# A change to a kernel

A Trainium2 kernel in raw Bass. Each change is traced through the code before it is run; then its result is given, and at the end why.

## The inputs

The reference program's inputs, by name, type and shape:

~~~text
x: float32 [8, 256, 1024]
itok_B_0_23: int32 [8]
itok_B_6_15: int32 [8]
L0_cond_W: float32 [1024, 1024]
L0_cond_b: float32 [1024]
L0_cond_lora_As: float32 [32, 1024, 16]
L0_cond_lora_Bs: float32 [32, 16, 1024]
L1_cond_base_weight: float32 [1024, 1024]
L1_cond_base_bias: float32 [1024]
L1_cond_lora_A_w: float32 [32, 16, 1024]
L1_cond_lora_B_w: float32 [32, 1024, 16]
~~~

## The kernel

This version passes the check below. Parts that the changes do not touch are left out, as marked.

~~~python
from contextlib import ExitStack
import concourse.bass as bass
from concourse import mybir
F32 = mybir.dt.float32
F32R = mybir.dt.float32r
I32 = mybir.dt.int32
ALU = mybir.AluOpType
P = 128
HALF = 512
WARM = 8
DMA = 16
KH = 4
GROUP = 2
UNIT = {"u12": 0, "u11": 1, "v21": 2, "v22": 3, "v11": 4, "u21": 5, "u22": 6, "v12": 8,
        "us4": 0, "us3": 1, "us2": 1, "vt2": 4, "us1": 5, "vt3": 8, "vt1": 8, "vt4": 2,
        "m1": 7, "d11": 9, "t2": 0, "t3": 1, "t1": 2, "t4": 1}
SLOT = {"u11": 0, "v11": 1, "u12": 2, "v21": 3, "us3": 4, "vt3": 5, "us4": 0, "v22": 2, "us2": 4, "vt2": 0,
        "us1": 1, "u22": 3, "vt1": 5, "vt4": 2, "d11": 0, "t3": 4, "t2": 5, "d21": 1, "t1": 3, "t4": 2, "d22": 6}
REST = ("12", "21", "22")
PARTS = {"u11": KH, "v11": KH, "u12": 2, "v21": 2, "d21": KH, "d22": KH}
A11, A21, A12, A22, S1, S2, S3, S4 = range(8)
B11, B21, B22, T1, T2, T3, T4 = range(7)
def lora_pair(nc, xT, U11, V11, W0, W1T, A0, B0T, A1T, B1, b0, b1, idx0, idx1, out):
    B, _, _, QW = xT.shape
    TILES = 4
    CT = P // TILES
    assert U11.shape[0] == W0.shape[1] * GROUP == KH
    KT = 2 * KH
    D = KT * P
    QUAD = KH * HALF
    T = 2 * P
    NH = D // W0.shape[4]
    RK = A0.shape[-1]
    SLOTS = A0.shape[0]
    BR = B * RK
    assert BR == P and 2 * RK == CT and NH == 2 and QW == KH * P == HALF
    STACK = 6 * RK + 2
    ORDER_M7 = (1, 2, 3, 0)
    ORDER_M6 = (2, 3, 0, 1)
    ORDER_LAST = (3, 1, 2, 0)
    with ExitStack() as ctx:
        def sb(name, shape, dt):
            return ctx.enter_context(nc.sbuf_tensor(name, shape, dt))
        def sem(name):
            return ctx.enter_context(nc.semaphore(name))
# ... lines 46 to 50 left out
        with nc.sbuf_tensor("raw_a", [P, 4, QUAD], F32) as raw_a:
# ... lines 52 to 54 left out
        with nc.sbuf_tensor("raw_b", [P, 6, QUAD], F32) as raw_b:
# ... lines 56 to 61 left out
        with nc.sbuf_tensor("factor_sums", [P, 2, HALF], F32) as factor_sums:
# ... lines 63 to 65 left out
        c_rows = sb("c_rows", [P, D], F32R)
# ... lines 67 to 74 left out
        rb_dram = nc.dram_tensor("rb_rows", (B, STACK, D), F32, kind="Internal").ap()
        t_dram = nc.dram_tensor("t_sums", (BR, 1), F32, kind="Internal").ap()
# ... lines 77 to 82 left out
        rb = [rb_hl[0:STACK, s, :] for s in range(2)]
# ... lines 84 to 89 left out
        CW = HALF
        c_hl = [c_rows[0:NH * CT, part * CW:(part + 1) * CW] for part in range(2)]
        gt_raw = g_all[:, KH:KT, :].rearrange("p k n -> p (k n)")
        def raw(name):
            at = UNIT[name]
            return raw_a[:, at, :] if at < 4 else raw_b[:, at - 4, :]
        def raw_k(name, k, n=1):
            return raw(name)[:, k * HALF:(k + n) * HALF]
        def op(name, part):
            return ops[:, SLOT[name], part, :]
        def op_k(name, part, k, n=1):
            return op(name, part)[:, k * HALF:(k + n) * HALF]
        def d22(part, k):
            return late[:, 4 + part, k * HALF:(k + 1) * HALF]
        def t_op(t, part, k):
            if t == B22:
                return d22(part, k)
            return op_k({B11: "d11", B21: "d21", T1: "t1", T2: "t2", T3: "t3", T4: "t4"}[t], part, k)
        xr = [raw(q).rearrange("p (j n) -> p j n", j=4) for q in ("v22", "t1")]
        def x_op(j, part):
            return late[:, part if j <= A22 else 2 + part, (j % 4) * HALF:(j % 4 + 1) * HALF]
        stage_q = raw_a[:, 0:2, :].rearrange("p s (k n) -> p (s k) n", n=HALF)
        p1_c = [rows[:, 2, :], stage_q[:, 4, :]]
        c11 = [rows[:, 3, :], stage_q[:, 5, :]]
        u2 = [stage_q[:, 0, :], stage_q[:, 6, :]]
        u3 = [stage_q[:, 1, :], stage_q[:, 7, :]]
        u4 = [stage_q[:, 2, :], stage_q[:, 3, :]]
        c21, c22, c12 = u2, u3, u4
        s_raw = {S1: rows[:, 0, :], S2: rows[:, 1, :], S3: aa_room[:, HALF:2 * HALF], S4: rows[:, 0, :]}
        def x_raw(j, b):
            return xr[b % 2][:, j, :] if j <= A22 else s_raw[j]
        banks = [ctx.enter_context(nc.psum_tensor(f"bank{i}", [P, HALF], F32)) for i in range(8)]
        a_banks, b_banks = banks[0:KH], banks[KH:2 * KH]
        LAST = (banks[0], banks[1])
        X, Z, Y, V, W = (banks[i] for i in (4, 5, 3, 2, 0))
        warm_set = sem("warm_set")
        landed = {q: sem(f"landed_{q}") for q in ("u12", "u21", "u22", "v12", "v21", "v22")}
        first_landed = {q: [sem(f"landed_{q}_{g}") for g in range(KH)] for q in ("u11", "v11")}
        lora_landed = sem("lora_landed")
        b0t_landed = sem("b0t_landed")
        b1_landed = sem("b1_landed")
        idx_landed = sem("idx_landed")
        b0_landed = sem("b0_landed")
        bias1_landed = sem("bias1_landed")
        x_landed = [[sem(f"x_landed{s}{h}") for h in range(NH)] for s in range(2)]
        a0_landed = [sem(f"a0_landed{s}") for s in range(2)]
        r_bounced = sem("r_bounced")
        b1_bounced = sem("b1_bounced")
        bounced = sem("bounced")
        rb_landed = [sem(f"rb_landed{s}") for s in range(2)]
        stored = {q: sem(f"stored_{q}") for q in ("c11", "c12", "c21", "c22")}
        last_stored = [sem(f"last_stored{n}") for n in range(2)]
        ident_made = sem("ident_made")
        masks_made = sem("masks_made")
        bias_zeroed = sem("bias_zeroed")
        diag_added = sem("diag_added")
        diag_v22 = sem("diag_v22")
        diag_u22 = sem("diag_u22")
        summed = {q: sem(f"summed_{q}") for q in ("us1", "us2", "us3", "us4", "vt1", "vt2", "vt3", "vt4",
                                                  "t1", "t2", "t4")}
        hi = [sem(f"hi_of_place{s}") for s in range(7)]
        lo = [sem(f"lo_of_place{s}") for s in range(7)]
        m_done = {n: sem(f"m{n}_done") for n in range(1, 8)}
        m1_kept = sem("m1_kept")
        d11_kept = sem("d11_kept")
        e1_made = sem("e1_made")
        e1_put = sem("e1_put")
        e_put = sem("e_put")
        t3_kept = sem("t3_kept")
        lora_hi = sem("lora_hi")
# ... lines 160 to 189 left out
        op_lo = [sem(f"op_lo{j}") for j in range(8)]
        s_made = {j: sem(f"s_made{j}") for j in (S1, S2, S3, S4)}
        h_summed = sem("h_summed")
        h_moved = sem("h_moved")
        h_added = sem("h_added")
        h_hi = sem("h_hi")
        h_ready = sem("h_ready")
        p_done = [sem(f"p_done{n}") for n in range(8)]
        z_full = sem("z_full")
        kept = {u: sem(f"kept_{u}") for u in ("p1", "u2", "u3", "u4")}
        made = {q: sem(f"made_{q}") for q in ("c11", "c12", "c21", "c22")}
        block = ctx.enter_context(nc.Block())
        LAST_USE = {A11: 1, A12: 2, S4: 3, A22: 4, S1: 5, S2: 6, S3: 7}
        def filled(q, n):
            ahead = list(SLOT)[:list(SLOT).index(q)]
            return n + sum(PARTS.get(p, 1) for p in ahead if SLOT[p] == SLOT[q])
        def words(v):
            return v.bitcast(F32)
        @block.sync
        def _(sp):
            def load_x(b):
                if b == 1:
                    sp.wait_ge(lo[SLOT["t1"]], filled("t1", 1))
                if b >= 2:
                    for j in (A11, A12, A22):
                        sp.wait_ge(op_lo[j], b - 1)
                    for s in (S1, S2, S3, S4):
                        sp.wait_ge(s_made[s], b - 1)
                    sp.wait_ge(h_summed, b - 1)
                for h in range(NH):
                    sp.dma_start(xr[b % 2][:, 2 * h:2 * h + 2, :], xT[b, :, 2 * h:2 * h + 2, :]
                                 ).then_inc(x_landed[b % 2][h], DMA)
            def load_rb(b):
                if b >= 2:
                    sp.wait_ge(p_done[3], b - 1)
                    sp.wait_ge(p_done[4], b - 1)
                    sp.wait_ge(p_done[2], b - 1)
                    sp.wait_ge(z_full, b - 1)
                sp.dma_start(words(rb[b % 2]), rb_dram[b, :, :]).then_inc(rb_landed[b % 2], DMA)
            def store(b, q, h, name, tile):
                sp.wait_ge(made[name], b + 1)
                if b >= 1:
                    sp.wait_ge(stored[name], b * DMA)
                sp.dma_start(out[b * T + q * P:b * T + (q + 1) * P, h * HALF:(h + 1) * HALF], tile[b % 2]
                             ).then_inc(stored[name], DMA)
            for k in range(KH):
                for q, src in (("u11", U11), ("v11", V11)):
                    sp.dma_start(raw_k(q, k), src[k, :, :]).then_inc(first_landed[q][k], DMA)
            for q in ("u12", "v21", "u21", "v22", "v12", "u22"):
                src = W0 if q[0] == "u" else W1T
                sp.dma_start(raw(q).rearrange("p (g n) -> p g n", n=GROUP * HALF),
                             src[REST.index(q[1:]), :, :, :, :].rearrange("g p k n -> p g (k n)")
                             ).then_inc(landed[q], DMA)
            sp.wait_ge(bias_zeroed, 1)
            sp.dma_start(bias_sum[0:1, :], b1).then_inc(bias1_landed, DMA)
            sp.wait_ge(t_summed, 1)
            sp.dma_start(t_dram, t_sum[:, :]).then_inc(t_bounced, DMA)
            sp.wait_ge(t_zeroed, 1)
            sp.wait_ge(t_bounced, DMA)
            sp.dma_start(t_cols[RK:2 * RK, :], t_dram.rearrange("(b r) o -> r (b o)", r=RK),
                         allow_slow_non_contiguous=True).then_inc(t_landed, DMA)
            def bounce(n, src, done):
                for g, part in enumerate((0, 1, 0)):
                    at = (2 * g + n) * RK
                    sp.dma_start(rb_dram[:, at:at + RK, :], words(src[:, part, :])).then_inc(done, DMA)
            sp.wait_ge(b1_split, 2)
            bounce(1, b1_hl, b1_bounced)
# ... lines 257 to 262 left out
            sp.wait_ge(c_split, 2)
            for part in range(2):
                for j in range(NH):
                    sp.dma_start(rb_dram[:, 6 * RK + part, j * CW:(j + 1) * CW],
                                 words(c_hl[part][j * CT:j * CT + B, :])).then_inc(bounced, DMA)
            sp.wait_ge(r_bounced, 3 * DMA)
            sp.wait_ge(b1_bounced, 3 * DMA)
            sp.wait_ge(bounced, 2 * NH * DMA)
            sp.wait_ge(gt_summed, 2)
            for b in range(2):
                load_rb(b)
            for b in range(B):
                if b + 2 < B:
                    load_x(b + 2)
                if b == 0:
                    load_x(1)
                if 2 <= b + 1 < B:
                    load_rb(b + 1)
                store(b, 0, 0, "c11", c11)
                store(b, 1, 0, "c21", c21)
                store(b, 1, 1, "c22", c22)
                if b + 1 < B:
                    store(b, 0, 1, "c12", c12)
            for n in range(2):
                at = n * HALF // 2
                sp.wait_ge(made["c12"], B + n)
                sp.dma_start(out[(B - 1) * T:(B - 1) * T + P, HALF + at:HALF + at + HALF // 2],
                             c12[(B - 1) % 2][:, at:at + HALF // 2]).then_inc(last_stored[n], DMA)
            for q in ("c11", "c21", "c22"):
                sp.wait_ge(stored[q], B * DMA)
            sp.wait_ge(stored["c12"], (B - 1) * DMA)
            for n in range(2):
                sp.wait_ge(last_stored[n], DMA)
        @block.gpsimd
        def _(pool):
            nc.gpsimd.memset(ident[:, :], 0.0).then_inc(ident_made, 1)
            pool.wait_ge(ident_made, 1)
            nc.gpsimd.affine_select(out=ident[:, :], in_=ident[:, :], compare_op=ALU.not_equal, fill=1.0, base=0,
                                    pattern=[[-1, P]], channel_multiplier=1).then_inc(ident_made, 1)
            nc.gpsimd.memset(ones_b[:, :], 1.0)
            nc.gpsimd.memset(same_batch[:, :, :], 1.0).then_inc(masks_made, 1)
            pool.wait_ge(masks_made, 1)
            nc.gpsimd.affine_select(out=same_batch[:, :, :], in_=same_batch[:, :, :], compare_op=ALU.is_ge, fill=0.0,
                                    base=0, pattern=[[-RK, B], [0, RK]], channel_multiplier=1).then_inc(masks_made, 1)
            pool.wait_ge(masks_made, 2)
            nc.gpsimd.affine_select(out=same_batch[:, :, :], in_=same_batch[:, :, :], compare_op=ALU.is_ge, fill=0.0,
                                    base=RK - 1, pattern=[[RK, B], [0, RK]], channel_multiplier=-1
                                    ).then_inc(masks_made, 1)
            def adapter(b):
                return pool.value_load(idx[0:1, bass.ds(b, 1)], min_val=0, max_val=SLOTS - 1)
            pool.wait_ge(idx_landed, 2 * DMA)
            with pool.Fori(0, B) as b:
                i1 = adapter(b + B)
                pool.dma_start(a1_raw[:, bass.ds(b * BR, BR)],
                               A1T[bass.ds(i1, 1), :, :, :].rearrange("s p k r -> p (s k r)")).then_inc(lora_landed, DMA)
            with pool.Fori(0, B) as b:
                i0 = adapter(b)
                pool.dma_start(b0t_raw[:, bass.ds(b * BR, BR)],
                               B0T[bass.ds(i0, 1), :, :, :].rearrange("s p k r -> p (s k r)")).then_inc(b0t_landed, DMA)
            def load_a0(b):
                i0 = adapter(b)
                if b >= 2:
                    pool.wait_ge(aa_ready, 2 * (b - 1))
                pool.dma_start(a0_raw[:, b % 2, :], A0[bass.ds(i0, 1), :, :, :].rearrange("s p k r -> p (s k r)")
                               ).then_inc(a0_landed[b % 2], DMA)
            load_a0(0)
            load_a0(1)
            pool.wait_ge(lora_lo, 3)
            pool.wait_ge(b_sum_made, 1)
            for b in range(B):
                i1 = adapter(B + b)
                pool.dma_start(b1_raw[b * RK:(b + 1) * RK, :],
                               B1[bass.ds(i1, 1), :, :].rearrange("s r n -> (s r) n")).then_inc(b1_landed, DMA)
            pool.wait_ge(masks_made, 3)
            pool.wait_ge(r_passed, NH)
            for s in range(2):
                if s:
                    pool.wait_ge(ones_set, s)
                nc.gpsimd.memset(h_stack[s][6 * RK:6 * RK + 2, :].bitcast(F32), 1.0).then_inc(ones_set, 1)
            for b in range(2, B):
                load_a0(b)
        @block.scalar
        def _(act):
            def high_first(k):
                for n, q in enumerate(("u11", "v11")):
                    act.wait_ge(diag_added, 2 * k + n + 1)
                    nc.scalar.copy(op_k(q, 0, k), raw_k(q, k)).then_inc(hi[SLOT[q]], 1)
            def high_half(q, k):
                act.wait_ge(landed[q], DMA)
                nc.scalar.copy(op_k(q, 0, k, 2), raw_k(q, k, 2)).then_inc(hi[SLOT[q]], 1)
            def high(q):
                nc.scalar.copy(op(q, 0), raw(q)).then_inc(hi[SLOT[q]], 1)
            def high_factors(n):
                src, to, landed = ((a1_raw, a1, lora_landed), (b0t_raw, b0w, b0t_landed))[n]
                act.wait_ge(landed, B * DMA)
                nc.scalar.copy(to[:, :, 0:BR].rearrange("p k (b r) -> p b k r", b=B),
                               src.rearrange("p (b k r) -> p b k r", b=B, k=KT)).then_inc(lora_hi, 1)
                if n == 1:
                    act.wait_ge(b0_landed, DMA)
                    nc.scalar.copy(b0w[:, :, 2 * BR], b0_raw[:, :]).then_inc(lora_hi, 1)
            def gt_copy(h):
                act.wait_ge(gt_summed, h + 1)
                if h == 0:
                    act.wait_ge(lora_lo, 1)
                    act.wait_ge(a_diff_made, 1)
                else:
                    act.wait_ge(g_turned, 1)
                nc.scalar.copy(gt_raw, b_banks[0][:, :]).then_inc(gt_copied, 1)
            def st_copy():
                act.wait_ge(st_summed, 1)
                nc.scalar.copy(scratch[:, 0:2 * BR + 2], a_banks[1][:, 0:2 * BR + 2]).then_inc(st_copied, 1)
            def put_e1(m):
                nc.scalar.copy(a_banks[m][:, :], raw_k("m1", m)).then_inc(e1_put, 1)
            def put_e(m):
                act.wait_ge(m_done[6], ORDER_M6.index(m) + 1)
                act.wait_ge(t3_kept, KH)
                if m == 0:
                    act.wait_ge(gt_copied, 2)
                nc.scalar.copy(b_banks[m][:, :], a_banks[m][:, :]).then_inc(e_put, 1)
            def high_r(h):
                act.wait_ge(r_summed, h + 1)
                nc.scalar.mul(r_hl[:, 0, h * HALF:(h + 1) * HALF], a_banks[h][:, :], 2.0).then_inc(r_hi, 1)
            def high_x(j, b):
                if j <= A22:
                    act.wait_ge(x_landed[b % 2][j // 2], (b // 2 + 1) * DMA)
                else:
                    act.wait_ge(s_made[j], b + 1)
                if b >= 1:
                    act.wait_ge(p_done[LAST_USE[j]], b)
                nc.scalar.copy(x_op(j, 0), x_raw(j, b)).then_inc(op_hi[j], 1)
            def keep_p1(b):
                act.wait_ge(p_done[1], b + 1)
                if b == 1:
                    act.wait_ge(lo[SLOT["t4"]], filled("t4", 1))
                if b >= 2:
                    act.wait_ge(kept["u2"], b - 1)
                    act.wait_ge(kept["u3"], b - 1)
                nc.scalar.copy(p1_c[b % 2], X[:, :]).then_inc(kept["p1"], 1)
            def put_c11(b):
                act.wait_ge(p_done[2], b + 1)
                if b >= 2:
                    act.wait_ge(stored["c11"], (b - 1) * DMA)
                nc.scalar.copy(c11[b % 2], X[:, :]).then_inc(made["c11"], 1)
            act.dma_start(idx[0:1, B:2 * B], idx1).then_inc(idx_landed, DMA)
            act.dma_start(idx[0:1, 0:B], idx0).then_inc(idx_landed, DMA)
            act.dma_start(b0_raw[:, :], b0).then_inc(b0_landed, DMA)
            for k in range(KH):
                high_first(k)
            high_half("u12", 0)
            high_half("u12", 2)
            for m in range(KH):
                if m == 1:
                    high_half("v21", 0)
                act.wait_ge(m_done[1], m + 1)
                nc.scalar.copy(raw_k("m1", m), a_banks[m][:, :]).then_inc(m1_kept, 1)
            high_half("v21", 2)
            act.wait_ge(summed["us3"], 1)
            high("us3")
            high_factors(0)
            act.wait_ge(summed["vt3"], 1)
            high("vt3")
            for m in range(KH):
                act.wait_ge(m_done[2], m + 1)
                nc.scalar.copy(raw_k("d11", m), a_banks[m][:, :]).then_inc(d11_kept, 1)
            gt_copy(0)
            act.wait_ge(summed["us4"], 1)
# ... lines 429 to 435 left out
            act.wait_ge(b_sum_made, 1)
            nc.scalar.copy(b_sums[:, :, 0:BR].rearrange("p k (b r) -> p b k r", b=B),
                           b_sum_raw.rearrange("p (b k r) -> p b k r", b=B, k=KH)).then_inc(b_sum_hi, 1)
            act.wait_ge(e1_made, KH)
# ... lines 440 to 443 left out
            for n, m in enumerate(ORDER_M7):
                act.wait_ge(m_done[3], n + 1)
                nc.scalar.copy(raw_k("t3", m), b_banks[m][:, :]).then_inc(t3_kept, 1)
            act.wait_ge(summed["vt2"], 1)
            high("vt2")
# ... lines 449 to 452 left out
            act.wait_ge(b1_landed, B * DMA)
            nc.scalar.copy(b1_hl[:, 0, :], b1_raw).then_inc(b1_split, 1)
            act.wait_ge(st_step, 2)
            nc.scalar.copy(s_hl[:, 0, :], s_t).then_inc(st_step, 1)
            act.wait_ge(r_passed, 1)
            act.wait_ge(diag_u22, KH)
# ... lines 459 to 475 left out
            act.wait_ge(c_summed, 1)
            nc.scalar.copy(c_hl[0], b_banks[2][0:NH * CT, :]).then_inc(c_split, 1)
            act.wait_ge(c_split, 2)
            put_e(2)
# ... lines 480 to 485 left out
            def high_d22(n):
                act.wait_ge(m_done[5], n + 1)
                nc.scalar.copy(d22(0, ORDER_LAST[n]), b_banks[ORDER_LAST[n]][:, :]).then_inc(hi[SLOT["d22"]], 1)
            def high_d21(n):
                act.wait_ge(m_done[4], n + 1)
                nc.scalar.copy(op_k("d21", 0, ORDER_LAST[n]), a_banks[ORDER_LAST[n]][:, :]).then_inc(hi[SLOT["d21"]], 1)
            act.wait_ge(lo[SLOT["vt1"]], filled("vt1", 1))
            act.wait_ge(summed["t2"], 1)
# ... lines 494 to 512 left out
            for j in (A12, S2, S1, A22):
                high_x(j, 1)
            for b in range(1, B):
                if b == 1:
                    for j in (S3, S4):
                        high_x(j, 1)
                else:
                    high_x(S4, b)
                keep_p1(b)
                if b + 1 < B:
                    high_x(A11, b + 1)
                    high_x(S2, b + 1)
                put_c11(b)
                if b + 1 < B:
                    high_x(A12, b + 1)
                    high_x(S1, b + 1)
                    high_x(S3, b + 1)
                    high_x(A22, b + 1)
        @block.vector
        def _(dve):
            def add_diagonal(q, added):
                dve.wait_ge(landed[q], DMA)
                for k in range(KH):
                    at = k * HALF + k * P
                    nc.vector.tensor_tensor(raw(q)[:, at:at + P], raw(q)[:, at:at + P], ident[:, :], ALU.add
                                            ).then_inc(added, 1)
                dve.wait_ge(added, KH)
            def diagonal(k):
                for q in ("u11", "v11"):
                    dve.wait_ge(first_landed[q][k], DMA)
                    if k == 0 and q == "u11":
                        dve.wait_ge(ident_made, 2)
                    block_k = raw_k(q, k)[:, k * P:(k + 1) * P]
                    nc.vector.tensor_tensor(block_k, block_k, ident[:, :], ALU.add).then_inc(diag_added, 1)
            def low_first(k):
                for q in ("u11", "v11"):
                    dve.wait_ge(hi[SLOT[q]], filled(q, k + 1))
                    nc.vector.tensor_tensor(op_k(q, 1, k), raw_k(q, k), op_k(q, 0, k), ALU.subtract
                                            ).then_inc(lo[SLOT[q]], 1)
            def low_half(q, k):
                dve.wait_ge(hi[SLOT[q]], filled(q, k // 2 + 1))
                nc.vector.tensor_tensor(op_k(q, 1, k, 2), raw_k(q, k, 2), op_k(q, 0, k, 2), ALU.subtract
                                        ).then_inc(lo[SLOT[q]], 1)
            def low(q):
                dve.wait_ge(hi[SLOT[q]], filled(q, 1))
                nc.vector.tensor_tensor(op(q, 1), raw(q), op(q, 0), ALU.subtract).then_inc(lo[SLOT[q]], 1)
            def combine(q, left, right, how):
                nc.vector.tensor_tensor(raw(q), raw(left), raw(right), how).then_inc(summed[q], 1)
            def low_factors(n):
                src, to = ((a1_raw, a1), (b0t_raw, b0w))[n]
                dve.wait_ge(lora_hi, n + 1)
                nc.vector.tensor_tensor(to[:, :, BR:2 * BR].rearrange("p k (b r) -> p b k r", b=B),
                                        src.rearrange("p (b k r) -> p b k r", b=B, k=KT),
                                        to[:, :, 0:BR].rearrange("p k (b r) -> p b k r", b=B),
                                        ALU.subtract).then_inc(lora_lo, 1)
                if n == 1:
                    dve.wait_ge(lora_hi, 3)
                    nc.vector.tensor_tensor(b0w[:, :, 2 * BR + 1], b0_raw[:, :], b0w[:, :, 2 * BR],
                                            ALU.subtract).then_inc(lora_lo, 1)
            def halves(v):
                v = v.rearrange("p (b k r) -> p b k r", b=B, k=KT)
                return v[:, :, 0:KH, :], v[:, :, KH:KT, :]
            def g_copy(h):
                dve.wait_ge(g_turned, h + 1)
                nc.vector.tensor_copy(g_all[:, h * KH:(h + 1) * KH, :].rearrange("p k n -> p (k n)"),
                                      (a_banks[0], b_banks[3])[h][:, :]).then_inc(g_made, 1)
            def make_e1(n):
                m = ORDER_M7[n]
                dve.wait_ge(m_done[7], n + 1)
                nc.vector.tensor_tensor(raw_k("m1", m), b_banks[m][:, :], raw_k("m1", m), ALU.add
                                        ).then_inc(e1_made, 1)
            def bias_add(n, q, k, h, column):
                cols = slice(h * HALF, (h + 1) * HALF)
                if n >= 2:
                    dve.wait_ge(bias_step, n - 1)
                nc.vector.scalar_tensor_tensor(out=bias_sum[:, cols], in0=raw_k(q, k), scalar=column,
                                               in1=bias_sum[:, cols], op0=ALU.mult, op1=ALU.add
                                               ).then_inc(bias_step, 1)
            def bias_first(k):
                bias_add(2 * k, "v11", k, 0, b0_raw[:, k:k + 1])
                bias_add(2 * k + 1, "vt3", k, 1, b0_raw[:, k:k + 1])
            def bias_last(k):
                bias_add(2 * KH + 2 * k, "v21", k, 0, b0_raw[:, KH + k:KH + k + 1])
                bias_add(2 * KH + 2 * k + 1, "v22", k, 1, b0_sum[:, k:k + 1])
            def low_r(h):
                cols = slice(h * HALF, (h + 1) * HALF)
                dve.wait_ge(r_hi, h + 1)
                nc.vector.scalar_tensor_tensor(out=r_hl[:, 1, cols], in0=a_banks[h][:, :], scalar=2.0,
                                               in1=r_hl[:, 0, cols], op0=ALU.mult, op1=ALU.subtract
                                               ).then_inc(r_lo, 1)
            def low_d22(n):
                m = ORDER_LAST[n]
                dve.wait_ge(hi[SLOT["d22"]], filled("d22", n + 1))
                nc.vector.tensor_tensor(d22(1, m), b_banks[m][:, :], d22(0, m), ALU.subtract).then_inc(lo[SLOT["d22"]], 1)
                nc.vector.tensor_tensor(raw_k("t1", m), b_banks[m][:, :], raw_k("t2", m), ALU.subtract
                                        ).then_inc(summed["t1"], 1)
            def low_d21(n):
                m = ORDER_LAST[n]
                dve.wait_ge(hi[SLOT["d21"]], filled("d21", n + 1))
                nc.vector.tensor_tensor(op_k("d21", 1, m), a_banks[m][:, :], op_k("d21", 0, m), ALU.subtract
                                        ).then_inc(lo[SLOT["d21"]], 1)
                nc.vector.tensor_tensor(raw_k("t4", m), a_banks[m][:, :], raw_k("t2", m), ALU.subtract
                                        ).then_inc(summed["t4"], 1)
            def low_x(j, b):
                dve.wait_ge(op_hi[j], b + 1)
                nc.vector.tensor_tensor(x_op(j, 1), x_raw(j, b), x_op(j, 0), ALU.subtract).then_inc(op_lo[j], 1)
            def x_here(j, b):
                dve.wait_ge(x_landed[b % 2][j // 2], (b // 2 + 1) * DMA)
            def sum_s1(b):
                x_here(A21, b)
                x_here(A22, b)
                if b >= 1:
                    dve.wait_ge(op_lo[S4], b)
                nc.vector.tensor_tensor(s_raw[S1], x_raw(A21, b), x_raw(A22, b), ALU.add).then_inc(s_made[S1], 1)
            def sum_s2(b):
                x_here(A11, b)
                if b >= 1:
                    dve.wait_ge(op_lo[S2], b)
                dve.wait_ge(s_made[S1], b + 1)
                nc.vector.tensor_tensor(s_raw[S2], s_raw[S1], x_raw(A11, b), ALU.subtract).then_inc(s_made[S2], 1)
            def sum_s3(b):
                x_here(A21, b)
                if b == 0:
                    dve.wait_ge(b_sum_lo, 1)
                else:
                    dve.wait_ge(op_lo[S3], b)
                nc.vector.tensor_tensor(s_raw[S3], x_raw(A11, b), x_raw(A21, b), ALU.subtract).then_inc(s_made[S3], 1)
            def sum_s4(b):
                x_here(A12, b)
                dve.wait_ge(op_lo[S1], b + 1)
                dve.wait_ge(s_made[S2], b + 1)
                nc.vector.tensor_tensor(s_raw[S4], x_raw(A12, b), s_raw[S2], ALU.subtract).then_inc(s_made[S4], 1)
            def factors(b):
                s = b % 2
                dve.wait_ge(a0_landed[s], (b // 2 + 1) * DMA)
                dve.wait_ge(g_made, NH)
                if b == 0:
                    dve.wait_ge(a_diff_lo, 1)
                if b >= 2:
                    dve.wait_ge(h_summed, b - 1)
                nc.vector.tensor_copy(aa[:, s, :, 0:RK], a0_raw[:, s, :].rearrange("p (k r) -> p k r", k=KT)
                                      ).then_inc(aa_ready, 1)
                nc.vector.tensor_copy(aa[:, s, :, RK:2 * RK], g_all[:, :, b * RK:(b + 1) * RK]).then_inc(aa_ready, 1)
            def stack_h(b):
# ... lines 657 to 662 left out
                for j in range(2, TILES):
                    dve.wait_ge(h_moved, b * (TILES - 1) + j - 1)
                    nc.vector.tensor_tensor(h_tmp, bank[j * CT:(j + 1) * CT, 0:T], h_tmp, ALU.add).then_inc(h_moved, 1)
                dve.wait_ge(h_moved, (b + 1) * (TILES - 1))
                if b == 0:
                    dve.wait_ge(t_landed, DMA)
                nc.vector.scalar_tensor_tensor(out=h_sum[:, :], in0=bank[0:CT, 0:T], scalar=t_cols[:, b:b + 1],
                                               in1=h_tmp, op0=ALU.add, op1=ALU.add).then_inc(h_added, 1)
                dve.wait_ge(h_added, b + 1)
                if b >= 2:
                    dve.wait_ge(p_done[2], b - 1)
                    dve.wait_ge(p_done[3], b - 1)
                    dve.wait_ge(p_done[4], b - 1)
                    dve.wait_ge(z_full, b - 1)
                nc.vector.tensor_copy(h_stack[s][0:2 * RK, :], h_sum[:, :]).then_inc(h_hi, 1)
# ... lines 678 to 681 left out
            def make_u2(b):
                dve.wait_ge(p_done[6], b + 1)
                dve.wait_ge(kept["p1"], b + 1)
                if b == 0:
                    dve.wait_ge(lo[SLOT["t2"]], filled("t2", 1))
                    dve.wait_ge(summed["t4"], KH)
                if b >= 2:
                    dve.wait_ge(stored["c21"], (b - 1) * DMA)
                nc.vector.tensor_tensor(u2[b % 2], Y[:, :], p1_c[b % 2], ALU.add).then_inc(kept["u2"], 1)
            def make_u4(b):
                dve.wait_ge(p_done[5], b + 1)
                if b >= 2:
                    dve.wait_ge(stored["c12"], (b - 1) * DMA)
                dve.wait_ge(kept["u2"], b + 1)
                nc.vector.tensor_tensor(u4[b % 2], Z[:, :], u2[b % 2], ALU.add).then_inc(kept["u4"], 1)
            def make_u3(b):
                dve.wait_ge(p_done[7], b + 1)
                if b >= 2:
                    dve.wait_ge(stored["c22"], (b - 1) * DMA)
                nc.vector.tensor_tensor(u3[b % 2], Y[:, :], p1_c[b % 2], ALU.add).then_inc(kept["u3"], 1)
            def put_c21(b):
                dve.wait_ge(p_done[4], b + 1)
                dve.wait_ge(kept["u3"], b + 1)
                dve.wait_ge(kept["u4"], b + 1)
                nc.vector.tensor_tensor(c21[b % 2], V[:, :], u3[b % 2], ALU.add).then_inc(made["c21"], 1)
            def put_c22(b):
                dve.wait_ge(z_full, b + 1)
                dve.wait_ge(made["c21"], b + 1)
                nc.vector.tensor_tensor(c22[b % 2], Z[:, :], u3[b % 2], ALU.add).then_inc(made["c22"], 1)
            def put_c12_last():
                b = B - 1
                dve.wait_ge(kept["u4"], b + 1)
                for n in range(2):
                    cols = slice(n * HALF // 2, (n + 1) * HALF // 2)
                    dve.wait_ge(p_done[3], b + 1 + n)
                    nc.vector.tensor_tensor(c12[b % 2][:, cols], LAST[n][:, 0:HALF // 2], u4[b % 2][:, cols], ALU.add
                                            ).then_inc(made["c12"], 1)
            def put_c12(b):
                dve.wait_ge(p_done[3], b + 1)
                dve.wait_ge(kept["u4"], b + 1)
                nc.vector.tensor_tensor(c12[b % 2], W[:, :], u4[b % 2], ALU.add).then_inc(made["c12"], 1)
            nc.vector.memset(c_rows[:, 0:HALF].bitcast(F32), 0.0).then_inc(warm_set, 1)
            nc.vector.memset(bias_sum, 0.0).then_inc(bias_zeroed, 1)
            nc.vector.memset(t_cols[:, :], 0.0).then_inc(t_zeroed, 1)
            for k in range(KH):
                diagonal(k)
                low_first(k)
            low_half("u12", 0)
            low_half("u12", 2)
            low_half("v21", 0)
            dve.wait_ge(landed["u21"], DMA)
            dve.wait_ge(lo[SLOT["u11"]], filled("u11", KH))
            combine("us3", "u21", "u11", ALU.subtract)
            low_half("v21", 2)
            add_diagonal("v22", diag_v22)
            dve.wait_ge(lora_landed, B * DMA)
            first, second = halves(a1_raw)
            nc.vector.tensor_tensor(a_diff_raw.rearrange("p (b k r) -> p b k r", b=B, k=KH), second, first, ALU.subtract
                                    ).then_inc(a_diff_made, 1)
            low_factors(0)
# ... lines 742 to 746 left out
            dve.wait_ge(lo[SLOT["us3"]], filled("us3", 1))
            combine("us2", "u22", "us3", ALU.add)
            dve.wait_ge(summed["us2"], 1)
            dve.wait_ge(lo[SLOT["u12"]], filled("u12", 2))
            combine("us4", "us2", "u12", ALU.subtract)
            dve.wait_ge(b0_landed, DMA)
            nc.vector.tensor_tensor(b0_sum[:, :], b0_raw[:, 0:KH], b0_raw[:, KH:KT], ALU.add).then_inc(b0_summed, 1)
            dve.wait_ge(bias1_landed, DMA)
            dve.wait_ge(summed["vt3"], 1)
# ... lines 756 to 777 left out
            bias_first(3)
            dve.wait_ge(lo[SLOT["v11"]], filled("v11", KH))
            dve.wait_ge(bias_step, 2 * KH)
            combine("vt2", "v11", "vt3", ALU.subtract)
# ... lines 782 to 785 left out
            dve.wait_ge(masks_made, 3)
            nc.vector.tensor_tensor(s_t, scratch[:, 0:BR], scratch[:, BR:2 * BR], ALU.add).then_inc(st_step, 1)
            nc.vector.tensor_tensor(t_sum[:, :], scratch[:, 2 * BR:2 * BR + 1], scratch[:, 2 * BR + 1:2 * BR + 2],
                                    ALU.add).then_inc(t_summed, 1)
            dve.wait_ge(st_step, 1)
            nc.vector.tensor_tensor(s_t, s_t, same_batch[:, :, :].rearrange("p b r -> p (b r)"),
# ... lines 792 to 904 left out
        def _(pe):
            mm = nc.tensor.matmul
            def left(q, part, k, m):
                return op_k(q, part, k)[:, m * P:(m + 1) * P]
            def high_pass(u, v, bank, m, k, on_top=False):
                return mm(bank[:, :], left(u, 0, k, m), op_k(v, 0, k), start=(k == 0 and not on_top), stop=False,
                          skip_group_check=on_top)
            def low_passes(u, v, bank, m, k, on_top=False):
                mm(bank[:, :], left(u, 0, k, m), op_k(v, 1, k), start=False, stop=False, skip_group_check=on_top)
                return mm(bank[:, :], left(u, 1, k, m), op_k(v, 0, k), start=False, stop=(k == KH - 1),
                          skip_group_check=on_top)
            def row_block(u, v, bank, m, on_top):
                for k in range(KH):
                    high_pass(u, v, bank, m, k, on_top)
                    last = low_passes(u, v, bank, m, k, on_top)
                return last
            def gt_passes(q, at, start, stop):
                for k in range(KH):
                    high_a, low_a = a1[:, at + k, 0:BR], a1[:, at + k, BR:2 * BR]
                    mm(b_banks[0][:, :], high_a, op_k(q, 0, k), start=(start and k == 0), stop=False)
                    mm(b_banks[0][:, :], high_a, op_k(q, 1, k), start=False, stop=False)
                    last = mm(b_banks[0][:, :], low_a, op_k(q, 0, k), start=False, stop=(stop and k == KH - 1))
                return last
            def turn(h, bank):
                pe.wait_ge(gt_copied, h + 1)
                for k in range(KH):
                    last = nc.tensor.transpose(bank[:, k * P:(k + 1) * P], gt_raw[:, k * P:(k + 1) * P], ident[:, :])
                last.then_inc(g_turned, 1)
            def r_passes(rows_b, q, bank, start):
                for k in range(KH):
                    high_b, low_b = rows_b[:, k, 0:BR], rows_b[:, k, BR:2 * BR]
                    mm(bank[:, :], high_b, op_k(q, 0, k), start=(start and k == 0), stop=False)
                    mm(bank[:, :], high_b, op_k(q, 1, k), start=False, stop=False)
                    last = mm(bank[:, :], low_b, op_k(q, 0, k), start=False, stop=False)
                return last
            pe.wait_ge(warm_set, 1)
            for _ in range(WARM):
                mm(banks[7][:, :], c_rows[:, 0:P], c_rows[:, 0:HALF], start=True, stop=True)
            for k in range(KH):
                pe.wait_ge(hi[SLOT["u11"]], filled("u11", k + 1))
                pe.wait_ge(hi[SLOT["v11"]], filled("v11", k + 1))
                if k < KH - 1:
                    for m in range(KH):
                        high_pass("u11", "v11", a_banks[m], m, k)
                pe.wait_ge(lo[SLOT["u11"]], filled("u11", k + 1))
                pe.wait_ge(lo[SLOT["v11"]], filled("v11", k + 1))
                for m in range(KH):
                    if k == KH - 1:
                        high_pass("u11", "v11", a_banks[m], m, k)
                    last = low_passes("u11", "v11", a_banks[m], m, k)
                    if k == KH - 1:
                        last.then_inc(m_done[1], 1)
            for k in range(0, KH, 2):
                pe.wait_ge(hi[SLOT["u12"]], filled("u12", k // 2 + 1))
                pe.wait_ge(hi[SLOT["v21"]], filled("v21", k // 2 + 1))
                for m in range(KH):
                    if k == 0:
                        pe.wait_ge(m1_kept, m + 1)
                    for kk in (k, k + 1):
                        high_pass("u12", "v21", a_banks[m], m, kk, True)
                pe.wait_ge(lo[SLOT["u12"]], filled("u12", k // 2 + 1))
                pe.wait_ge(lo[SLOT["v21"]], filled("v21", k // 2 + 1))
                for m in range(KH):
                    for kk in (k, k + 1):
                        last = low_passes("u12", "v21", a_banks[m], m, kk, True)
                    if k == KH - 2:
                        last.then_inc(m_done[2], 1)
            pe.wait_ge(lora_lo, 1)
            gt_passes("u11", 0, True, False)
            gt_passes("u12", KH, False, True).then_inc(gt_summed, 1)
            pe.wait_ge(lo[SLOT["us3"]], filled("us3", 1))
            pe.wait_ge(lo[SLOT["vt3"]], filled("vt3", 1))
# ... lines 977 to 985 left out
            for n, m in enumerate(ORDER_M7):
                pe.wait_ge(e1_made, n + 1)
                row_block("us4", "v22", b_banks[m], m, True).then_inc(m_done[3], 1)
            pe.wait_ge(lora_lo, 3)
            pe.wait_ge(d11_kept, 2)
# ... lines 991 to 1004 left out
            for h in range(NH):
                cols = slice(h * HALF, (h + 1) * HALF)
                mm(a_banks[h][:, :], s_hl[:, 0, :], b1_hl[:, 0, cols], start=False, stop=False)
                mm(a_banks[h][:, :], s_hl[:, 0, :], b1_hl[:, 1, cols], start=False, stop=False)
                mm(a_banks[h][:, :], s_hl[:, 1, :], b1_hl[:, 0, cols], start=False, stop=True).then_inc(r_summed, 1)
            pe.wait_ge(lo[SLOT["us2"]], filled("us2", 1))
            pe.wait_ge(lo[SLOT["vt2"]], filled("vt2", 1))
            for n, m in enumerate(ORDER_M6):
                pe.wait_ge(e1_put, n + 1)
                row_block("us2", "vt2", a_banks[m], m, True).then_inc(m_done[6], 1)
            pe.wait_ge(t3_kept, KH)
            pe.wait_ge(bias_step, 2 * KT)
# ... lines 1017 to 1023 left out
            gt_passes("us1", 0, True, False)
            gt_passes("u22", KH, False, True).then_inc(gt_summed, 1)
            pe.wait_ge(lo[SLOT["vt1"]], filled("vt1", 1))
            for n, m in enumerate(ORDER_LAST):
                pe.wait_ge(e_put, n + 1)
                row_block("us1", "vt1", b_banks[m], m, True).then_inc(m_done[5], 1)
            pe.wait_ge(lo[SLOT["vt4"]], filled("vt4", 1))
            for n, m in enumerate(ORDER_LAST):
                row_block("u22", "vt4", a_banks[m], m, True).then_inc(m_done[4], 1)
                if n == 1:
                    pe.wait_ge(lo[SLOT["d22"]], filled("d22", 1))
                    pe.wait_ge(summed["t1"], 1)
                    turn(1, b_banks[3])
            def product(b, x, t, bank, start):
                pe.wait_ge(op_lo[x], b + 1)
                for k in range(KH):
                    tok = slice(k * P, (k + 1) * P)
                    hi, lo = x_op(x, 0)[:, tok], x_op(x, 1)[:, tok]
                    mm(bank[:, :], hi, t_op(t, 0, k), start=(start and k == 0), stop=False, skip_group_check=not start)
                    mm(bank[:, :], hi, t_op(t, 1, k), start=False, stop=False, skip_group_check=not start)
                    last = mm(bank[:, :], lo, t_op(t, 0, k), start=False, stop=(k == KH - 1),
                              skip_group_check=not start)
                return last
            def ranks(b, q, h, bank):
                return mm(bank[:, :], h_stack[b % 2][0:STACK, q * P:(q + 1) * P], rb[b % 2][:, h * HALF:(h + 1) * HALF],
                          start=False, stop=True, skip_group_check=True)
            def stacked(b):
                pe.wait_ge(h_ready, b + 1)
                pe.wait_ge(rb_landed[b % 2], (b // 2 + 1) * DMA)
                if b == 0:
                    pe.wait_ge(ones_set, 2)
            def h_product(b):
# ... lines 1056 to 1064 left out
                for k in range(KT):
                    kh, tok, j = k // KH, slice(k % KH * P, (k % KH + 1) * P), k % TILES
                    last = mm(banks[6 + s][j * CT:(j + 1) * CT, 0:T], aa[:, s, k, :],
                              xr[s][:, 2 * kh:2 * kh + 2, tok], start=(k < TILES), stop=(k >= KT - TILES))
                last.then_inc(h_summed, 1)
            def p1(b):
                if b == 0:
                    pe.wait_ge(lo[SLOT["d11"]], filled("d11", 1))
                    pe.wait_ge(lo[SLOT["d22"]], filled("d22", KH))
                    pe.wait_ge(summed["t1"], KH)
                else:
                    pe.wait_ge(made["c11"], b)
                product(b, A11, B11, X, True).then_inc(p_done[1], 1)
            def p2(b):
                if b == 0:
                    pe.wait_ge(lo[SLOT["d21"]], filled("d21", KH))
                pe.wait_ge(kept["p1"], b + 1)
                product(b, A12, B21, X, False)
                stacked(b)
                ranks(b, 0, 0, X).then_inc(p_done[2], 1)
            def p3_last():
                b = B - 1
                pe.wait_ge(made["c12"], b)
                pe.wait_ge(op_lo[S4], b + 1)
                for n in range(2):
                    cols = slice(n * HALF // 2, (n + 1) * HALF // 2)
                    for k in range(KH):
                        tok = slice(k * P, (k + 1) * P)
                        hi_x, lo_x = x_op(S4, 0)[:, tok], x_op(S4, 1)[:, tok]
                        mm(LAST[n][:, 0:HALF // 2], hi_x, t_op(B22, 0, k)[:, cols], start=(k == 0), stop=False)
                        mm(LAST[n][:, 0:HALF // 2], hi_x, t_op(B22, 1, k)[:, cols], start=False, stop=False)
                        mm(LAST[n][:, 0:HALF // 2], lo_x, t_op(B22, 0, k)[:, cols], start=False, stop=False)
                    mm(LAST[n][:, 0:HALF // 2], h_stack[b % 2][0:STACK, 0:P],
                       rb[b % 2][:, HALF + n * HALF // 2:HALF + (n + 1) * HALF // 2], start=False, stop=True
                       ).then_inc(p_done[3], 1)
            def p3(b):
                if b == 0:
                    pe.wait_ge(lo[SLOT["d21"]], filled("d21", KH))
                    pe.wait_ge(summed["t4"], KH)
                else:
                    pe.wait_ge(made["c12"], b)
                product(b, S4, B22, W, True)
                stacked(b)
                ranks(b, 0, 1, W).then_inc(p_done[3], 1)
            def p4(b):
                if b == 0:
                    pe.wait_ge(lo[SLOT["t4"]], filled("t4", 1))
                else:
                    pe.wait_ge(made["c21"], b)
                product(b, A22, T4, V, True)
                ranks(b, 1, 0, V).then_inc(p_done[4], 1)
            def p5(b):
                if b == 0:
                    pe.wait_ge(lo[SLOT["t1"]], filled("t1", 1))
                else:
                    pe.wait_ge(made["c22"], b)
                product(b, S1, T1, Z, True).then_inc(p_done[5], 1)
            def fill_z(b):
                pe.wait_ge(kept["u4"], b + 1)
                ranks(b, 1, 1, Z).then_inc(z_full, 1)
            def p6(b):
                if b == 0:
                    pe.wait_ge(lo[SLOT["t2"]], filled("t2", 1))
                    pe.wait_ge(lo[SLOT["d21"]], filled("d21", 1))
                    pe.wait_ge(summed["t4"], 1)
                else:
                    pe.wait_ge(kept["u3"], b)
                product(b, S2, T2, Y, True).then_inc(p_done[6], 1)
            def p7(b):
                if b == 0:
                    pe.wait_ge(lo[SLOT["t3"]], filled("t3", 1))
                pe.wait_ge(kept["u2"], b + 1)
                product(b, S3, T3, Y, False).then_inc(p_done[7], 1)
            h_product(0)
            for b in range(B):
# ... lines 1140 to 1154 left out
def kernel(x, itok_B_0_23, itok_B_6_15, L0_cond_W, L0_cond_b, L0_cond_lora_As, L0_cond_lora_Bs,
# ... lines 1156 to 1160 left out
    B, T, D = x.shape
    kt = D // P
    def by_partition(a, axis):
        a = np.asarray(a)
        a = np.moveaxis(a, axis, 1)
        a = a.reshape(a.shape[0], kt, P, *a.shape[2:])
        return np.moveaxis(a, 2, 1)
    xq = x.reshape(B, 2, P, 2, kt // 2, P).transpose(0, 5, 3, 1, 4, 2).reshape(B, P, 4, kt // 2 * P)
    def quadrants(w):
        w = w.reshape(2, kt // 2 // GROUP, GROUP, P, 2, D // 2)
        first = w[0, :, :, :, 0, :].reshape(kt // 2, P, D // 2)
        rest = [w[half[0], :, :, :, half[1], :].transpose(0, 2, 1, 3) for half in ((0, 1), (1, 0), (1, 1))]
        return first, rest
# ... lines 1174 to 1192 left out
    for name, a in ins.items():
        a = np.ascontiguousarray(a)
        arrays[name] = a
        args.append(nc.dram_tensor(name, a.shape, mybir.dt.from_np(a.dtype), kind="ExternalInput").ap())
    out = nc.dram_tensor("out", (B * T, D), F32, kind="ExternalOutput").ap()
# ... lines 1198 to 1201 left out
~~~

## The check

Each version is built for the chip and then run in the instruction-level simulator with its race detector on. The run must end, and the outputs must be finite and agree with the reference within bounds. A version can fail by a data race, a semaphore race, a deadlock, NaN or inf, wrong values, a read of memory that it has not written, or a refusal by the build. The simulator fills memory that was never written with NaN and refuses most reads of bytes that still belong to an earlier tile.

## Change 1, to the kernel above

~~~diff
--- before.py
+++ after.py
@@ -7,7 +7,7 @@
 ALU = mybir.AluOpType
 P = 128
 HALF = 512
-WARM = 8
+WARM = 16
 DMA = 16
 KH = 4
 GROUP = 2
@@ -138,6 +138,7 @@
         bounced = sem("bounced")
         rb_landed = [sem(f"rb_landed{s}") for s in range(2)]
         stored = {q: sem(f"stored_{q}") for q in ("c11", "c12", "c21", "c22")}
+        last_put = sem("last_put")
         last_stored = [sem(f"last_stored{n}") for n in range(2)]
         ident_made = sem("ident_made")
         masks_made = sem("masks_made")
@@ -285,7 +286,7 @@
                     store(b, 0, 1, "c12", c12)
             for n in range(2):
                 at = n * HALF // 2
-                sp.wait_ge(made["c12"], B + n)
+                sp.wait_ge(made["c12"], (B, B + 2)[n])
                 sp.dma_start(out[(B - 1) * T:(B - 1) * T + P, HALF + at:HALF + at + HALF // 2],
                              c12[(B - 1) % 2][:, at:at + HALF // 2]).then_inc(last_stored[n], DMA)
             for q in ("c11", "c21", "c22"):
@@ -528,6 +529,13 @@
                     high_x(S1, b + 1)
                     high_x(S3, b + 1)
                     high_x(A22, b + 1)
+            act.wait_ge(kept["u4"], B)
+            act.wait_ge(made["c12"], B - 1)
+            for n in range(2):
+                at = n * HALF // 2
+                nc.scalar.copy(LAST[n][:, 0:HALF // 2], c12[(B - 1) % 2][:, at:at + HALF // 2]).then_inc(last_put, 1)
+            act.wait_ge(p_done[3], B + 1)
+            nc.scalar.copy(c12[(B - 1) % 2][:, HALF // 2:HALF // 2 + P], LAST[1][:, 0:P]).then_inc(made["c12"], 1)
         @block.vector
         def _(dve):
             def add_diagonal(q, added):
@@ -711,16 +719,16 @@
             def put_c12_last():
                 b = B - 1
                 dve.wait_ge(kept["u4"], b + 1)
-                for n in range(2):
-                    cols = slice(n * HALF // 2, (n + 1) * HALF // 2)
+                for n, cols in ((0, slice(0, HALF // 2)), (1, slice(HALF // 2 + P, HALF))):
                     dve.wait_ge(p_done[3], b + 1 + n)
-                    nc.vector.tensor_tensor(c12[b % 2][:, cols], LAST[n][:, 0:HALF // 2], u4[b % 2][:, cols], ALU.add
-                                            ).then_inc(made["c12"], 1)
+                    at = n * HALF // 2
+                    nc.vector.tensor_copy(c12[b % 2][:, cols], LAST[n][:, cols.start - at:cols.stop - at]
+                                          ).then_inc(made["c12"], 1)
             def put_c12(b):
                 dve.wait_ge(p_done[3], b + 1)
                 dve.wait_ge(kept["u4"], b + 1)
                 nc.vector.tensor_tensor(c12[b % 2], W[:, :], u4[b % 2], ALU.add).then_inc(made["c12"], 1)
-            nc.vector.memset(c_rows[:, 0:HALF].bitcast(F32), 0.0).then_inc(warm_set, 1)
+            nc.vector.memset(c_rows[:, 0:2 * P].bitcast(F32), 0.0).then_inc(warm_set, 1)
             nc.vector.memset(bias_sum, 0.0).then_inc(bias_zeroed, 1)
             nc.vector.memset(t_cols[:, :], 0.0).then_inc(t_zeroed, 1)
             for k in range(KH):
@@ -939,7 +947,7 @@
                 return last
             pe.wait_ge(warm_set, 1)
             for _ in range(WARM):
-                mm(banks[7][:, :], c_rows[:, 0:P], c_rows[:, 0:HALF], start=True, stop=True)
+                mm(banks[7][:, 0:2 * P], c_rows[:, 0:P], c_rows[:, 0:2 * P], start=True, stop=True)
             for k in range(KH):
                 pe.wait_ge(hi[SLOT["u11"]], filled("u11", k + 1))
                 pe.wait_ge(hi[SLOT["v11"]], filled("v11", k + 1))
@@ -1084,19 +1092,22 @@
                 ranks(b, 0, 0, X).then_inc(p_done[2], 1)
             def p3_last():
                 b = B - 1
-                pe.wait_ge(made["c12"], b)
                 pe.wait_ge(op_lo[S4], b + 1)
                 for n in range(2):
+                    pe.wait_ge(last_put, n + 1)
                     cols = slice(n * HALF // 2, (n + 1) * HALF // 2)
                     for k in range(KH):
                         tok = slice(k * P, (k + 1) * P)
                         hi_x, lo_x = x_op(S4, 0)[:, tok], x_op(S4, 1)[:, tok]
-                        mm(LAST[n][:, 0:HALF // 2], hi_x, t_op(B22, 0, k)[:, cols], start=(k == 0), stop=False)
-                        mm(LAST[n][:, 0:HALF // 2], hi_x, t_op(B22, 1, k)[:, cols], start=False, stop=False)
-                        mm(LAST[n][:, 0:HALF // 2], lo_x, t_op(B22, 0, k)[:, cols], start=False, stop=False)
+                        mm(LAST[n][:, 0:HALF // 2], hi_x, t_op(B22, 0, k)[:, cols], start=False, stop=False,
+                           skip_group_check=True)
+                        mm(LAST[n][:, 0:HALF // 2], hi_x, t_op(B22, 1, k)[:, cols], start=False, stop=False,
+                           skip_group_check=True)
+                        mm(LAST[n][:, 0:HALF // 2], lo_x, t_op(B22, 0, k)[:, cols], start=False, stop=False,
+                           skip_group_check=True)
                     mm(LAST[n][:, 0:HALF // 2], h_stack[b % 2][0:STACK, 0:P],
-                       rb[b % 2][:, HALF + n * HALF // 2:HALF + (n + 1) * HALF // 2], start=False, stop=True
-                       ).then_inc(p_done[3], 1)
+                       rb[b % 2][:, HALF + n * HALF // 2:HALF + (n + 1) * HALF // 2], start=False, stop=True,
+                       skip_group_check=True).then_inc(p_done[3], 1)
             def p3(b):
                 if b == 0:
                     pe.wait_ge(lo[SLOT["d21"]], filled("d21", KH))
~~~

### Trace

1. The hunks in order.
   - `WARM` goes from 8 to 16.
   - A semaphore `last_put` is added.
   - The SP wait for the two last stores on `made["c12"]` becomes B and B + 2.
   - The Activation queue gets a tail: two copies of `c12[(B-1)%2]` into `LAST[0]` and `LAST[1]`, then a copy of `LAST[1][:, 0:P]` back to SBUF, which increments `made["c12"]`.
   - `put_c12_last` becomes two copies, columns 0:256 and 384:512.
   - The warm memset covers `c_rows` columns 0:256, and the warm matmuls use 256 columns of `banks[7]`.
   - `p3_last` drops its wait on `made["c12"]`, waits on `last_put`, and accumulates with `start=False`.

2. Constants. `CT` is 32, so `RK` is 16, and `BR == P` gives B = 8. The last batch is b = 7, with parity 1. `c12` is `u4`, so `c12[1]` is `stage_q[:, 3, :]`, 512 fp32 columns.

3. Warm-up. Do the matmuls read anything unset? They read `c_rows[:, 0:P]` and `c_rows[:, 0:2 * P]`, that is columns 0:256, and the memset covers exactly those on all 128 partitions. `warm_set` still carries one increment and one wait. In the printed lines, `c_rows` is also used through `c_hl`, rows 0:64. `c_hl[0]` is written by an Activation copy before the bounce, and SP waits `c_split` of 2. The first opening of `banks[7]` afterwards is in left-out lines. A matmul that opens a group clears the bits of the whole bank, so fewer warmed columns leave no dependence there.

4. Seeds. Are `banks[0]` and `banks[1]` free when Activation writes them? `W` is `banks[0]`. Its last reader before the tail is `put_c12(6)` on Vector, which brings `made["c12"]` to 7. Activation waits for B - 1 = 7, which also implies that p3 of b = 6 has finished. `banks[1]` was last used in printed code as `a_banks[1]`: product 4, then the `high_d21` and `low_d21` reads. P1 of batch 0 and everything after it come later than those reads: p2 waits on `lo[SLOT["d21"]]`, and `kept["u4"]` of 8 is far behind. The parts of `h_product` and `stack_h` that are printed use `banks[6 + s]`.

5. Seed source. `nc.scalar.copy(LAST[n][:, 0:HALF // 2], c12[1][...])` reads `u4[1]`. `make_u4(7)` writes it and then raises `kept["u4"]` to 8, which Activation waits for. Both operands are fp32, so the PSUM write has a legal 4-byte dtype.

6. Does the Tensor engine add onto the seed or overwrite it? The Trainium skill's PSUM page states that Scalar writes leave the written-bits alone and that a matmul without the first flag adds only where the bit is set, with a warning against nonzero seeds. For `banks[0]`, p3 of b = 6 wrote all 512 columns on 128 partitions, so the bits are set. For `banks[1]`, `row_block("u22", "vt4", a_banks[1], ...)` wrote all 512 columns with `start=False`, which sets bits, and no printed matmul clears them later. Both seeds are therefore added to, and the sum equals the old `LAST + u4`.

7. PE side. The removed `pe.wait_ge(made["c12"], b)` guarded `W`. `last_put` of 1 comes only after Activation's wait for 7, so the guard is inherited. `last_put` of 2 guards `banks[1]`. `stacked(7)` is not called in `p3_last`, and it was not called there before either. `p_done[3]` is 7 before the tail, 8 after n = 0 and 9 after n = 1.

8. Deadlock. Activation's tail follows its last `put_c11(7)`. It needs `kept["u4"]` of 8, which comes from p5 and Vector; the order of the last products on PE is left out (lines 1140 to 1154). The earlier last use of `u4` was after p3 on Vector. If p3_last preceded p5 on PE, a cycle would appear; the printed lines do not show the order, so nothing is claimed.

9. Do the writes into `c12[1]` clash with the seed reads? Vector's n = 0 copy waits `p_done[3]` of 8, which follows `last_put` of 1, so it follows the seed read of 0:256. The n = 1 pieces wait for 9, after `last_put` of 2. The pieces 0:256, 256:384 and 384:512 tile the row without overlap, and the slice `cols.start - at` gives 128:256 of `LAST[1]`. The values are complete.

10. Who can satisfy each wait on `made["c12"]`? It stands at 7 after b = 6. Three increments remain: V0 (Vector, columns 0:256, after `p_done[3]` of 8), A (Activation, columns 256:384, after 9) and V1 (Vector, columns 384:512, after 9). SP first waits for B = 8, then stores columns 0:256. Is A ordered behind V0? A needs only `act.wait_ge(p_done[3], B + 1)`. PE's n = 1 matmuls write `banks[1]` and wait on `last_put`, not on Vector. No line makes Activation wait for V0. If Vector is late, A takes the count from 7 to 8, and SP stores columns 0:256 before V0 has put them there. In the old code both last increments came from Vector in queue order, so 8 always meant V0. Here the wait for 8 can be met by an increment from either engine.

11. The wait for B + 2 = 10 needs all three increments and is sound. Activation's own wait for 7 is also sound, because V0, V1 and A all come after `last_put`, hence after that wait.

12. Bank sharing. After `p_done[3]` of 9, Activation reads `LAST[1][:, 0:128]` and Vector reads `LAST[1][:, 128:256]`. Both are in `banks[1]`, on all partitions, and nothing orders them. The PSUM page of the Trainium skill says that two different engines on one bank and quadrant collide, reads against reads included and disjoint columns too. This is a second fault, of the bank-conflict kind; whether a checker that looks at ordering reports two reads is less certain.

13. Weighing. The arithmetic, bits, seeds and removed guard hold. Two faults stand: the ambiguous wait for 8 on `made["c12"]`, and the unordered reads of `banks[1]`. The wait for 8 is reached earlier in the run, and its ambiguity is in the structure of the semaphore, whatever the timing. The bank conflict depends on two reads being counted as a conflict. The forecast is a semaphore race on `made["c12"]`, with the bank conflict as the next most likely report.

Verdict before the run: it fails with a semaphore race (chance of passing: 10 in 100).

### Result

The version failed with a data race.

~~~text
PsumBankConflict: PSUM bank conflict (core 0): Activation READ(bank1) and the earlier DVE READ(bank1) both use PSUM bank 1, partitions 0-31, and nothing orders them: the earlier instruction is DVE instruction #318 and engine Activation is only synchronized with DVE instructions through #313.
Prior Instruction I-1770 : DVE TensorCopy wait:S[p_done3]>=9 out=[dt.float32@raw_a_set+1920:[[8192, 128], [1, 128]]] in=[dt.float32@bank1_set+128:[[512, 128], [1, 128]]]  update:S[made_c12]++1
Current Instruction I-979 : ACT TensorCopy wait:S[p_done3]>=9 out=[dt.float32@raw_a_set+1792:[[8192, 128], [1, 128]]] in=[dt.float32@bank1_set:[[512, 128], [1, 128]]]  update:S[made_c12]++1
~~~

## Trying a fix

Step 12 found it: Activation I-979 and DVE I-1770 both wait only for p_done3 of 9 and read bank1 unordered. Making Activation wait for `made["c12"]` of B + 1 = 9 orders it after both Vector copies, which also cures step 10's ambiguous count of 8.

~~~diff
--- before.py
+++ after.py
@@ -536,4 +536,5 @@
                 nc.scalar.copy(LAST[n][:, 0:HALF // 2], c12[(B - 1) % 2][:, at:at + HALF // 2]).then_inc(last_put, 1)
             act.wait_ge(p_done[3], B + 1)
+            act.wait_ge(made["c12"], B + 1)
             nc.scalar.copy(c12[(B - 1) % 2][:, HALF // 2:HALF // 2 + P], LAST[1][:, 0:P]).then_inc(made["c12"], 1)
         @block.vector
~~~

Vector alone can now raise the count from 7 to 8 and 9, in queue order; Activation then reads `banks[1]` and raises it to 10. SP's 8 means the first copy, and its 10 means all three. No cycle arises, because neither Vector copy waits for this Activation copy. The remaining risk is a wrong seed sum in `banks[1]`, whose written-bits rest partly on left-out lines and which a value comparison would show only now. A pass is expected. Chance of passing: 90 in 100.

The patched version passed the check.

The pass confirms that Activation's copy, placed behind both Vector copies, clears the reported pair and that values and waits hold; it was not run on a chip. It cures the fault. The step 10 mend follows from the code, but no run isolated it. Given up is the overlap of the two engines' copies out of `banks[1]`. Vector could equally copy all of columns 256:512 itself, since no overlap is left.

## Why change 1 failed

The rule that decides is on the Trainium skill's PSUM page: two engines that access one bank and quadrant at once collide, reads against reads and disjoint columns included. Before the change Vector alone read both halves of `LAST`, in queue order, so no second engine read `banks[1]` there.

On a chip (not run), one PE increment releases both reads, so overlap is likely. The page then gives `PSUM_COLLISION`, status 1004, and mostly wrong data.

The trace in hindsight. Step 12 found the reported pair. It then called it "less certain" that a checker reports two reads, though the rule it cited includes them.

Step 13 is the false step, in ranking the semaphore fault first because "The wait for 8 is reached earlier in the run". Reaching the wait early is not yet a fault. The wait for 8 becomes ambiguous only through Activation's increment of `made["c12"]`. The copy carrying that increment must first read `LAST[1][:, 0:P]`, and that read is already the unordered one. The printed `.then_inc(made["c12"], 1)` on that copy showed this.

The semaphore fault of step 10 is real by the code, but no run shows it. In the patched version Activation's increment is ordered after the increments that the wait for 8 counts, so it is safe.

The possible cycle left open in step 8 did not occur, since the patched version ran to its end.

Step 4's "P1 of batch 0 and everything after it come later than those reads" does not follow from the printed lines. `p1(0)` waits on nothing of `d21`. What the seed needs still holds: `make_u2(0)` waits for `summed["t4"]` of `KH`, and `kept["u4"]` of 8 comes after it.

Step 6's "equals the old" holds only up to rounding, because the seed is now added first.

To carry over. When a change splits the evacuation of one PSUM bank between ScalarE and VectorE on the same 32-partition quadrant, look for an ordering between the two reads, even at disjoint columns. When ranking it against a semaphore fault, check whether the increment in question belongs to an instruction that must first make the conflicting access.
